# Second node phase (batch norm, layer norm, ELU, left/right projections): deeper software pipeline, doubled SBUF buffers and split semaphores

A Trainium2 kernel in raw Bass, reviewed for correctness before it was run.

## The reference

~~~python
import numpy as np
import jax
import jax.numpy as jnp
def _softmax(x, axis=-1):
    return jax.nn.softmax(x, axis=axis)
def _gelu(x):
    return jax.nn.gelu(x, approximate=True)
def _silu(x):
    return jax.nn.silu(x)
def _sigmoid(x):
    return jax.nn.sigmoid(x)
def _layernorm(x, axis=-1, eps=1e-05):
    m = jnp.mean(x, axis=axis, keepdims=True)
    v = jnp.var(x, axis=axis, keepdims=True)
    return (x - m) / jnp.sqrt(v + eps)
def _scatter_add(tgt, idx, src, axis=0):
    return tgt.at[idx].add(src)
def _segment_sum(src, seg, n):
    return jax.ops.segment_sum(src, seg, n)
kernel_name = 'mk_gnn_resnorm_d2_gnn_r32_78d33a'
def setup_inputs(seed: int=0):
    np.random.seed(seed)
    _w = jnp.asarray
    def _rec_inputs():
        import jax
        import jax.numpy as jnp
        _gk = jax.random.key(seed)
        x = -0.000202 + 1 * jax.random.normal(jax.random.fold_in(_gk, 1), (50000, 128), jnp.float32)
        src = jax.random.randint(jax.random.fold_in(_gk, 2), (50000,), 0, 50000, jnp.int32)
        dst = jax.random.randint(jax.random.fold_in(_gk, 3), (50000,), 0, 50000, jnp.int32)
        _o = jnp.argsort(dst, stable=True)
        src = src[_o]
        dst = dst[_o]
        edge_attr_2 = 0.000452788 + 0.999756 * jax.random.normal(jax.random.fold_in(_gk, 11), (50000, 2), jnp.float32)
        return (x, src, dst, edge_attr_2)
    x, src, dst, edge_attr_2 = _rec_inputs()
    def _L0_gnn_setup():
        import jax, jax.numpy as jnp
        import numpy as np
        N, E, D, H, O = (50000, 25000, 128, 128, 128)
        BN_EPS = 1e-05
        key = jax.random.key(seed)
        ks = jax.random.split(key, 6)
        x = jax.random.normal(ks[0], (N, D), dtype=jnp.float32)
        edge_index = jax.random.randint(ks[1], (2, E), 0, N, dtype=jnp.int64)
        W_msg = jax.random.normal(ks[2], (2 * D, H), dtype=jnp.float32) * (1.0 / np.sqrt(2 * D))
        b_msg = jnp.zeros((H,), dtype=jnp.float32)
        W_upd = jax.random.normal(ks[3], (D + H, O), dtype=jnp.float32) * (1.0 / np.sqrt(D + H))
        b_upd = jnp.zeros((O,), dtype=jnp.float32)
        prelu_a = jnp.full((1,), 0.25, dtype=jnp.float32)
        gamma = jnp.ones((O,), dtype=jnp.float32)
        beta = jnp.zeros((O,), dtype=jnp.float32)
        return {'x': x, 'edge_index': edge_index, 'W_msg': W_msg, 'b_msg': b_msg, 'W_upd': W_upd, 'b_upd': b_upd, 'prelu_a': prelu_a, 'gamma': gamma, 'beta': beta}
    _L0_gnn_all = _L0_gnn_setup()
    _L0_gnn_in = {k: v for k, v in _L0_gnn_all.items() if k in ('W_msg', 'b_msg', 'W_upd', 'b_upd', 'prelu_a', 'gamma', 'beta')}
    del _L0_gnn_all
    def _L1_gnn_setup():
        import jax, jax.numpy as jnp
        import numpy as np
        N, IN_DIM, HID, OUT_DIM, H, EDGE_DIM, E = (50000, 128, 128, 128, 4, 2, 25000)
        C = HID // H
        NEG_SLOPE = 0.2
        def _gatv2_encoder(x, edge_index, edge_attr, w_in, b_in, w_l, b_l, w_r, b_r, w_e, att, bias_conv, w_out, b_out):
            n = x.shape[0]
            h = jax.nn.elu(x @ w_in + b_in)
            x_l = (h @ w_l + b_l).reshape(n, H, C)
            x_r = (h @ w_r + b_r).reshape(n, H, C)
            loop = jnp.arange(n)
            src = jnp.concatenate([edge_index[0], loop])
            dst = jnp.concatenate([edge_index[1], loop])
            ea = jnp.concatenate([edge_attr, jnp.broadcast_to(edge_attr.mean(0), (n, edge_attr.shape[1]))], axis=0)
            e_feat = (ea @ w_e).reshape(-1, H, C)
            z = jax.nn.leaky_relu(x_l[src] + x_r[dst] + e_feat, NEG_SLOPE)
            alpha = jnp.einsum('ehc,hc->eh', z, att)
            m = jax.ops.segment_max(alpha, dst, num_segments=n)
            ex = jnp.exp(alpha - m[dst])
            s = jax.ops.segment_sum(ex, dst, num_segments=n)
            a = ex / s[dst]
            msg = x_l[src] * a[:, :, None]
            agg = jax.ops.segment_sum(msg, dst, num_segments=n).reshape(n, H * C)
            h2 = jax.nn.elu(agg + bias_conv)
            return h2 @ w_out + b_out
        key = jax.random.key(seed)
        ks = jax.random.split(key, 16)
        s_in = 1.0 / np.sqrt(IN_DIM)
        s_h = 1.0 / np.sqrt(HID)
        s_e = 1.0 / np.sqrt(EDGE_DIM)
        return {'x': jax.random.normal(ks[0], (N, IN_DIM), jnp.float32), 'edge_index': jax.random.randint(ks[1], (2, E), 0, N, jnp.int64), 'edge_attr': jax.random.normal(ks[2], (E, EDGE_DIM), jnp.float32), 'w_in': jax.random.normal(ks[3], (IN_DIM, HID), jnp.float32) * s_in, 'b_in': jnp.zeros((HID,), jnp.float32), 'w_l': jax.random.normal(ks[4], (HID, H * C), jnp.float32) * s_h, 'b_l': jnp.zeros((H * C,), jnp.float32), 'w_r': jax.random.normal(ks[5], (HID, H * C), jnp.float32) * s_h, 'b_r': jnp.zeros((H * C,), jnp.float32), 'w_e': jax.random.normal(ks[6], (EDGE_DIM, H * C), jnp.float32) * s_e, 'att': jax.random.normal(ks[7], (H, C), jnp.float32) * (1.0 / np.sqrt(C)), 'bias_conv': jnp.zeros((H * C,), jnp.float32), 'w_out': jax.random.normal(ks[8], (HID, OUT_DIM), jnp.float32) * s_h, 'b_out': jnp.zeros((OUT_DIM,), jnp.float32)}
    _L1_gnn_all = _L1_gnn_setup()
    _L1_gnn_in = {k: v for k, v in _L1_gnn_all.items() if k in ('w_in', 'b_in', 'w_l', 'b_l', 'w_r', 'b_r', 'w_e', 'att', 'bias_conv', 'w_out', 'b_out')}
    del _L1_gnn_all
    return {'x': x, 'src': src, 'dst': dst, 'edge_attr_2': edge_attr_2, 'L0_gnn_W_msg': _L0_gnn_in['W_msg'], 'L0_gnn_b_msg': _L0_gnn_in['b_msg'], 'L0_gnn_W_upd': _L0_gnn_in['W_upd'], 'L0_gnn_b_upd': _L0_gnn_in['b_upd'], 'L0_gnn_prelu_a': _L0_gnn_in['prelu_a'], 'L0_gnn_gamma': _L0_gnn_in['gamma'], 'L0_gnn_beta': _L0_gnn_in['beta'], 'L1_gnn_w_in': _L1_gnn_in['w_in'], 'L1_gnn_b_in': _L1_gnn_in['b_in'], 'L1_gnn_w_l': _L1_gnn_in['w_l'], 'L1_gnn_b_l': _L1_gnn_in['b_l'], 'L1_gnn_w_r': _L1_gnn_in['w_r'], 'L1_gnn_b_r': _L1_gnn_in['b_r'], 'L1_gnn_w_e': _L1_gnn_in['w_e'], 'L1_gnn_att': _L1_gnn_in['att'], 'L1_gnn_bias_conv': _L1_gnn_in['bias_conv'], 'L1_gnn_w_out': _L1_gnn_in['w_out'], 'L1_gnn_b_out': _L1_gnn_in['b_out']}
def reference(x, src, dst, edge_attr_2, L0_gnn_W_msg, L0_gnn_b_msg, L0_gnn_W_upd, L0_gnn_b_upd, L0_gnn_prelu_a, L0_gnn_gamma, L0_gnn_beta, L1_gnn_w_in, L1_gnn_b_in, L1_gnn_w_l, L1_gnn_b_l, L1_gnn_w_r, L1_gnn_b_r, L1_gnn_w_e, L1_gnn_att, L1_gnn_bias_conv, L1_gnn_w_out, L1_gnn_b_out):
    import jax
    import jax.numpy as jnp
    def _L0_gnn_ref(x, edge_index, W_msg, b_msg, W_upd, b_upd, prelu_a, gamma, beta):
        import jax, jax.numpy as jnp
        import numpy as np
        N, E, D, H, O = (50000, 25000, 128, 128, 128)
        BN_EPS = 1e-05
        src, dst = (edge_index[0], edge_index[1])
        n = x.shape[0]
        msg_in = jnp.concatenate([x[src], x[dst]], axis=-1)
        m = jax.nn.relu(msg_in @ W_msg + b_msg)
        agg = jax.ops.segment_sum(m, dst, num_segments=n)
        cnt = jax.ops.segment_sum(jnp.ones((m.shape[0],), m.dtype), dst, num_segments=n)
        agg = agg / jnp.maximum(cnt, 1.0)[:, None]
        h = jnp.concatenate([x, agg], axis=-1) @ W_upd + b_upd
        h = jnp.where(h >= 0, h, prelu_a[0] * h)
        mean = jnp.mean(h, axis=0)
        var = jnp.mean(jnp.square(h - mean), axis=0)
        out = (h - mean) * jax.lax.rsqrt(var + BN_EPS) * gamma + beta
        return out
    def _L1_gnn_ref(x, edge_index, edge_attr, w_in, b_in, w_l, b_l, w_r, b_r, w_e, att, bias_conv, w_out, b_out):
        import jax, jax.numpy as jnp
        import numpy as np
        N, IN_DIM, HID, OUT_DIM, H, EDGE_DIM, E = (50000, 128, 128, 128, 4, 2, 25000)
        C = HID // H
        NEG_SLOPE = 0.2
        def _gatv2_encoder(x, edge_index, edge_attr, w_in, b_in, w_l, b_l, w_r, b_r, w_e, att, bias_conv, w_out, b_out):
            n = x.shape[0]
            h = jax.nn.elu(x @ w_in + b_in)
            x_l = (h @ w_l + b_l).reshape(n, H, C)
            x_r = (h @ w_r + b_r).reshape(n, H, C)
            loop = jnp.arange(n)
            src = jnp.concatenate([edge_index[0], loop])
            dst = jnp.concatenate([edge_index[1], loop])
            ea = jnp.concatenate([edge_attr, jnp.broadcast_to(edge_attr.mean(0), (n, edge_attr.shape[1]))], axis=0)
            e_feat = (ea @ w_e).reshape(-1, H, C)
            z = jax.nn.leaky_relu(x_l[src] + x_r[dst] + e_feat, NEG_SLOPE)
            alpha = jnp.einsum('ehc,hc->eh', z, att)
            m = jax.ops.segment_max(alpha, dst, num_segments=n)
            ex = jnp.exp(alpha - m[dst])
            s = jax.ops.segment_sum(ex, dst, num_segments=n)
            a = ex / s[dst]
            msg = x_l[src] * a[:, :, None]
            agg = jax.ops.segment_sum(msg, dst, num_segments=n).reshape(n, H * C)
            h2 = jax.nn.elu(agg + bias_conv)
            return h2 @ w_out + b_out
        return _gatv2_encoder(x, edge_index, edge_attr, w_in, b_in, w_l, b_l, w_r, b_r, w_e, att, bias_conv, w_out, b_out)
    edge_index = jnp.stack([src, dst])
    x = _layernorm(x + _L0_gnn_ref(x, edge_index, L0_gnn_W_msg, L0_gnn_b_msg, L0_gnn_W_upd, L0_gnn_b_upd, L0_gnn_prelu_a, L0_gnn_gamma, L0_gnn_beta), axis=-1)
    x = _layernorm(x + _L1_gnn_ref(x, edge_index, edge_attr_2, L1_gnn_w_in, L1_gnn_b_in, L1_gnn_w_l, L1_gnn_b_l, L1_gnn_w_r, L1_gnn_b_r, L1_gnn_w_e, L1_gnn_att, L1_gnn_bias_conv, L1_gnn_w_out, L1_gnn_b_out), axis=-1)
    return x
_drawn_inputs = setup_inputs
def setup_inputs(seed=0):
    import zlib
    import numpy as np
    out = dict(_drawn_inputs(seed))
    spreads = {'L0_gnn_b_msg': (0.0, 0.1),
     'L0_gnn_b_upd': (0.0, 0.1),
     'L0_gnn_gamma': (1.0, 0.2),
     'L0_gnn_beta': (0.0, 0.1),
     'L1_gnn_b_in': (0.0, 0.1),
     'L1_gnn_b_l': (0.0, 0.1),
     'L1_gnn_b_r': (0.0, 0.8),
     'L1_gnn_bias_conv': (0.0, 0.1),
     'L1_gnn_b_out': (0.0, 0.1)}
    factors = {}
    for name, (base, spread) in spreads.items():
        noise = np.random.default_rng([zlib.crc32(name.encode()), seed]).standard_normal(out[name].shape)
        drawn = base * np.exp(spread * noise) if base else spread * noise
        out[name] = jnp.asarray(drawn.astype(out[name].dtype))
    for name, factor in factors.items():
        out[name] = (out[name] * factor).astype(out[name].dtype)
    return out
~~~

## The kernel before

This version passed the check below.

Parts that the change does not touch are left out, as marked.

~~~python
from contextlib import ExitStack
import concourse.bass as bass
from concourse import mybir
from concourse.alu_op_type import AluOpType as ALU
P = 128
D = 128
HEADS, C = 4, 32
TILES = 4
G = P * TILES
ROW3 = D + HEADS
ROWA = ROW3 + HEADS
BIG = 1.0e30
SKIP = 1 << 20
EPS = 1.0e-5
SLOPE = 0.2
LN_LINKS = 13
PARTS = 3
PAIRS = PARTS * PARTS
F32, I32, BF16 = mybir.dt.float32, mybir.dt.int32, mybir.dt.bfloat16
ACT = mybir.ActivationFunctionType
AX = mybir.AxisListType
def group_rows(table, g, width):
# ... lines 23 to 95 left out
def build(nc, x, src_col, dst_col, next_col, dst_row, next_row, prev_row, before_row, ea_row,
          W_msg, b_msg, W_upd, b_upd, prelu_a, gamma, beta,
          w_in, b_in, w_l, b_l, w_r, b_r, w_e, att, bias_conv, w_out, b_out, out, n_nodes, n_edges):
    NP = x.shape[0]
    GROUPS = NP // G
    EG = dst_row.shape[0]
    ET = EG * TILES
    VALID = n_nodes - (GROUPS - 1) * G
    assert GROUPS % 2 == 0 and EG % 2 == 0 and VALID % TILES == 0 and VALID > 0
    HALF = GROUPS // 2
    EHALF = EG // 2
    def scratch(name, shape):
        return nc.dram_tensor(name, shape, F32, kind="Internal").ap()
# ... lines 109 to 115 left out
    ea_parts = nc.dram_tensor("ea_parts", (EG, PAIRS * 2, G), BF16, kind="Internal").ap()
    we_parts = nc.dram_tensor("we_parts", (3, 2, D), BF16, kind="Internal").ap()
    top = ExitStack()
    with top:
        def sb(name, shape, dt=F32, ctx=top):
            return ctx.enter_context(nc.sbuf_tensor(name, shape, dt))
        def pb(name, shape=(P, G), ctx=top):
            return ctx.enter_context(nc.psum_tensor(name, list(shape), F32))
        def sem(name):
            return top.enter_context(nc.semaphore(name))
# ... lines 126 to 153 left out
        with ExitStack() as ctx:
# ... lines 155 to 218 left out
            def _(act):
# ... lines 220 to 225 left out
                for h in range(HEADS):
                    act.dma_start(attb[h * C:(h + 1) * C, h:h + 1], att[h:h + 1, :].rearrange("o c -> c o")).then_inc(att_in, 16)
                act.wait_ge(zeros, 3)
                for g in range(GROUPS):
                    act.dma_start(group_rows(sums1, g, ROWA), zero1[:, :, :]).then_inc(cleared, 16)
                act.wait_ge(att_in, 16 * HEADS)
            @block.gpsimd
            def _(pool):
                nc.gpsimd.memset(ident[:, :], 0.0).then_inc(id0, 1)
                pool.wait_ge(id0, 1)
                nc.gpsimd.affine_select(out=ident[:, :], in_=ident[:, :], compare_op=ALU.not_equal, fill=1.0, base=0,
# ... lines 237 to 239 left out
            def _(pe):
                pe.wait_ge(sum_ready, 1)
                nc.tensor.matmul(ps[0:2, 0:1], eas[:, :], ones_col[0:EG, :], start=True, stop=True).then_inc(mean_sum, 1)
                pe.wait_ge(mean_ready, 1)
                nc.tensor.matmul(ps[:, 1:2], we[:, :], emean[:, :], start=True, stop=True).then_inc(ebias_ready, 1)
            @block.vector
            def _(dve):
# ... lines 247 to 254 left out
                nc.vector.memset(ones_col[:, :], 1.0).then_inc(zeros, 1)
                nc.vector.memset(attb[:, :], 0.0).then_inc(att0, 1)
                dve.wait_ge(loaded, 16 * n_loads)
                dve.wait_ge(bias_in, 16 * 10)
# ... lines 259 to 286 left out
                dve.wait_ge(mean_sum, 1)
                nc.vector.tensor_scalar(emean[:, :], ps[0:2, 0:1], 1.0 / n_edges, None, ALU.mult).then_inc(mean_ready, 1)
                chain(nc.vector.tensor_tensor(bz, bl, br, ALU.add))
                chain(nc.vector.tensor_scalar(binm1, bin_, -1.0, None, ALU.add))
# ... lines 291 to 295 left out
        with ExitStack() as ctx:
# ... lines 297 to 322 left out
            def _(sp):
                def group(i, u):
# ... lines 325 to 327 left out
                    sp.dma_start(drow[u][:, :], dst_row[bass.ds(g, 1), :].rearrange("o q -> (o q)").partition_broadcast(P)
                                 ).then_inc(rows_in[u], 16)
                    sp.dma_start(frow[u][:, :], masks[bass.ds(g, 1), 2, :]).then_inc(rows_in[u], 16)
                run_groups(sp, group, EG)
            @block.gpsimd
            def _(pool):
                def hold(sem_, value):
                    need(pool, sem_, value, gate)
                def gather(i, u):
# ... lines 337 to 343 left out
                    for j in range(2):
                        for k in reversed(range(TILES)):
                            pool.indirect_dma_start(
                                out=xe[u][:, j, k, :], out_offset=None, in_=x,
                                in_offset=bass.IndirectOffsetOnAxis(ap=gidx[u][:, j, k:k + 1], axis=0)).then_inc(gathered[u], 16)
                def scatter(i, u):
                    g = i * 2 + u
# ... lines 351 to 370 left out
            def _(pe):
                pe.wait_ge(init, 1)
                def group(i, u):
# ... lines 374 to 383 left out
                    pe.wait_ge(xT_ready[1], g + 1)
                    nc.tensor.matmul(ps_m[:, :], wm[:, 1, :], xT[1][:, :], start=False, stop=True).then_inc(m_ps, 1)
                    pe.wait_ge(m_sb, g + 1)
                    need(pe, u_sb, g)
# ... lines 388 to 392 left out
                    pe.wait_ge(u_sb, g + 1)
                    pe.wait_ge(rows_in[u], (i + 1) * 32)
                    need(pe, osum_ready[1 - u], i + u)
                    for n, k in enumerate(reversed(range(TILES))):
# ... lines 397 to 399 left out
                        nc.tensor.matmul(ps_a[k][:, 0:D + 1], frow[u][:, k * P:(k + 1) * P], carry[(n + 1) % 2][:, :],
                                         start=False, stop=True).then_inc(agg_ps, 1)
                run_groups(pe, group, EG)
            @block.scalar
            def _(act):
                def group(i, u):
                    g = i * 2 + u
                    act.wait_ge(gathered_t[0][u], i + 1)
                    need(act, m_ps, g)
                    nc.scalar.activation(xT[0][:, :], ps_x[0][:, :], ACT.Copy).then_inc(xT_ready[0], 1)
                    act.wait_ge(m_ps, g + 1)
                    need(act, u_ps, g)
                    nc.scalar.activation(mT[:, :], ps_m[:, :], ACT.Relu, bias=bmsg).then_inc(m_sb, 1)
                    for n, k in enumerate(reversed(range(TILES))):
                        act.wait_ge(agg_ps, g * TILES + (n + 1))
                        nc.scalar.activation(carry[n % 2][:, :], ps_a[k][0:1, 0:D + 1], ACT.Copy).then_inc(carry_ready, 1)
                run_groups(act, group, EG)
            @block.vector
            def _(dve):
# ... lines 419 to 423 left out
                def group(i, u):
                    g = i * 2 + u
                    dve.wait_ge(rows_in[u], (i + 1) * 32)
                    need(dve, agg_ps, (g - 1) * TILES)
                    nc.vector.tensor_tensor(same[u][:, :, :], drow[u][:, :].rearrange("p (k q) -> p k q", k=TILES),
# ... lines 429 to 443 left out
        with ExitStack() as ctx:
# ... lines 445 to 455 left out
            def _(sp):
                def group(i, u):
                    g = i * 2 + u
                    need(sp, h_ps, g - 1, gate_sp)
                    sp.dma_start(xn[u][:, :, :], group_rows(x, g, D)).then_inc(rows_in[u], 16)
                    sp.dma_start(sn[u][:, :, :], group_rows(sums0, g, D)).then_inc(rows_in[u], 16)
                run_groups(sp, group, GROUPS)
            @block.gpsimd
            def _(pool):
                def group(i, u):
                    g = i * 2 + u
                    pool.wait_ge(h_sb, g + 1)
                    pool.sem_inc(gate, 1)
                    pool.dma_start(h_t[:, bass.ds(g * G, G)], hT[u][:, :]).then_inc(stored[u], 16)
                run_groups(pool, group, GROUPS)
                for u in range(2):
                    pool.wait_ge(stored[u], 16 * HALF)
            @block.tensor
            def _(pe):
                def group(i, u):
                    g = i * 2 + u
                    pe.wait_ge(rows_in[u], (i + 1) * 32)
                    need(pe, xt_sb, g - 1)
                    for k in range(TILES):
# ... lines 480 to 490 left out
            def _(act):
                def group(i, u):
                    g = i * 2 + u
                    act.wait_ge(xt_ps, g + 1)
                    need(act, h_ps, g)
                    nc.scalar.activation(xT[:, :], ps_x[u][:, :], ACT.Copy).then_inc(xt_sb, 1)
                    act.wait_ge(h_ps, g + 1)
                    need(act, h_sb, g)
                    nc.scalar.activation(hb[:, :], ps_h[u][:, :], ACT.Identity, bias=bupd).then_inc(hb_sb, 1)
                run_groups(act, group, GROUPS)
            @block.vector
            def _(dve):
                def group(i, u, valid=P):
                    g = i * 2 + u
                    dve.wait_ge(hb_sb, g + 1)
                    nc.vector.tensor_scalar(neg[:, :], hb[:, :], 0.0, alpha, ALU.min, ALU.mult).then_inc(neg_sb, 1)
                    dve.wait_ge(neg_sb, g + 1)
                    need(dve, stored[u], i * 16)
                    nc.vector.scalar_tensor_tensor(hT[u][:, :], hb[:, :], 0.0, neg[:, :], ALU.max, ALU.add).then_inc(h_sb, 1)
                    dve.wait_ge(h_sb, g + 1)
                    dve.sem_inc(gate_dve, 1)
                    if valid == P:
                        nc.vector.bn_stats(bn[:, bass.ds(g, 1), :].rearrange("p o s -> p (o s)"), hT[u][:, :]).then_inc(stat, 1)
                    else:
                        for k in range(TILES):
                            last = nc.vector.bn_stats(bn[:, g + k, :], hT[u][:, k * P:k * P + valid])
                        last.then_inc(stat, 1)
                for u in range(2):
                    group(0, u)
                with dve.Fori(1, HALF - 1) as i:
                    for u in range(2):
                        group(i, u)
                group(HALF - 1, 0)
                group(HALF - 1, 1, VALID // TILES)
                n = [0]
                def chain(ins):
                    n[0] += 1
                    ins.then_inc(bn_step, 1)
                    dve.wait_ge(bn_step, n[0])
                dve.wait_ge(stat, GROUPS)
                chain(nc.vector.bn_aggr(bnmv[:, :], bn[:, :, :].rearrange("p g s -> p (g s)")))
                for link in inv_sqrt_steps(nc, bn_scale, bnmv[:, 1:2], cols2[:, 5:6]):
                    chain(link())
                chain(nc.vector.tensor_tensor(bn_scale, bn_scale, gam, ALU.mult))
                chain(nc.vector.tensor_tensor(bn_shift, bnmv[:, 0:1], bn_scale, ALU.mult))
                chain(nc.vector.tensor_tensor(bn_shift, bet, bn_shift, ALU.subtract))
        with ExitStack() as ctx:
            xn = [sb(f"xn2{u}", [P, TILES, D], F32, ctx) for u in range(2)]
            hT = [sb(f"hT2{u}", [P, G], F32, ctx) for u in range(2)]
            yT = sb("yT", [P, G], F32, ctx)
            r = [sb(f"r2{u}", [P, TILES, D], F32, ctx) for u in range(2)]
            x1 = [sb(f"x1{u}", [P, TILES, D], F32, ctx) for u in range(2)]
            x1T = sb("x1T", [P, G], F32, ctx)
            ex, lin, el = sb("ex2", [P, G], F32, ctx), sb("lin2", [P, G], F32, ctx), sb("el2", [P, G], F32, ctx)
            zb, zs = sb("zb", [P, G], F32, ctx), sb("zs", [P, G], F32, ctx)
            xl = [sb(f"xlo{u}", [P, TILES, ROW3], F32, ctx) for u in range(2)]
            xr = [sb(f"xro{u}", [P, TILES, D], F32, ctx) for u in range(2)]
            stats = sb("st2", [P, TILES, 6], F32, ctx)
            mv = [sb(f"mv2{u}", [P, TILES, 2], F32, ctx) for u in range(2)]
            tiny = [sb(f"ty2{u}", [P, 3, TILES], F32, ctx) for u in range(2)]
            ps_y = [pb(f"ps_y{u}", ctx=ctx) for u in range(2)]
            ps_t, ps_h, ps_z = pb("ps_t", ctx=ctx), pb("ps_h", ctx=ctx), pb("ps_z", ctx=ctx)
            ps_l, ps_r, ps_s = pb("ps_l", ctx=ctx), pb("ps_r", ctx=ctx), pb("ps_s", ctx=ctx)
            rows_in = sem2("n2_in")
            st_x1, st_l, st_r = sem2("n2_st_x1"), sem2("n2_st_l"), sem2("n2_st_r")
            yt, y_ps, r_sb, nrm, x1_sb, x1t_ps, x1t_sb, h_ps = (sem("n2_" + s) for s in
                ("yt", "y_ps", "r_sb", "nrm", "x1_sb", "x1t_ps", "x1t_sb", "h_ps"))
            ex_sb, lin_sb, el_sb, lr_ps, z_ps, z_sb, s_ps, l_sb, r2_sb = (sem("n2_" + s) for s in
                ("ex_sb", "lin_sb", "el_sb", "lr_ps", "z_ps", "z_sb", "s_ps", "l_sb", "r2_sb"))
            zb_sb, stat_sb, mv_sb, dstep = sem("n2_zb"), sem("n2_stat"), sem("n2_mv"), sem("n2_step")
            block = ctx.enter_context(nc.Block())
            @block.sync
            def _(sp):
                def load(i, u):
                    g = i * 2 + u
                    need(sp, r_sb, g - 1, gate_sp)
                    need(sp, yt, g - 1, gate_sp)
                    sp.dma_start(hT[u][:, :], h_t[:, bass.ds(g * G, G)]).then_inc(rows_in[u], 16)
                    sp.dma_start(xn[u][:, :, :], group_rows(x, g, D)).then_inc(rows_in[u], 16)
                def store_x1(i, u):
                    g = i * 2 + u
                    need(sp, x1_sb, g + 1, gate_sp)
                    sp.dma_start(group_rows(x1_t, g, D), x1[u][:, :, :]).then_inc(st_x1[u], 16)
                def store_lr(i, u):
                    g = i * 2 + u
                    need(sp, r2_sb, g + 1, gate_sp)
                    sp.dma_start(group_rows(xr_t, g, D), xr[u][:, :, :]).then_inc(st_r[u], 16)
                    need(sp, l_sb, g * 2 + 2, gate_sp)
                    sp.dma_start(group_rows(xl_t, g, ROW3), xl[u][:, :, :]).then_inc(st_l[u], 16)
                run_stages(sp, [(load, 0), (store_x1, 3), (store_lr, 4)], GROUPS)
                for u in range(2):
                    for s in (st_x1[u], st_l[u], st_r[u]):
                        sp.wait_ge(s, 16 * HALF)
            @block.gpsimd
            def _(pool):
                def normalise(i, u):
                    g = i * 2 + u
                    need(pool, nrm, g + 1, gate)
                    need(pool, st_x1[u], i * 16, gate)
                    need(pool, x1t_ps, g - 1, gate)
                    for k in range(TILES):
                        last = nc.gpsimd.tensor_scalar(x1[u][:, k, :], r[u][:, k, :], tiny[u][:, 0, k:k + 1],
                                                       tiny[u][:, 1, k:k + 1], ALU.mult, ALU.add)
                    last.then_inc(x1_sb, 1)
                run_stages(pool, [(normalise, 2)], GROUPS)
            @block.tensor
            def _(pe):
                def turn_y(i, u):
                    g = i * 2 + u
                    pe.wait_ge(yt, g + 1)
                    need(pe, r_sb, g - 1)
                    for k in range(TILES):
                        last = nc.tensor.transpose(ps_y[u][:, k * P:(k + 1) * P], yT[:, k * P:(k + 1) * P], ident[:, :])
                    last.then_inc(y_ps, 1)
                def turn_x1(i, u):
                    g = i * 2 + u
                    pe.wait_ge(x1_sb, g + 1)
                    need(pe, x1t_sb, g)
                    for k in range(TILES):
                        last = nc.tensor.transpose(ps_t[:, k * P:(k + 1) * P], x1[u][:, k, :], ident[:, :])
                    last.then_inc(x1t_ps, 1)
                def hidden(i, u):
                    g = i * 2 + u
                    pe.wait_ge(x1t_sb, g + 1)
                    need(pe, lin_sb, g)
                    nc.tensor.matmul(ps_h[:, :], win[:, :], x1T[:, :], start=True, stop=True).then_inc(h_ps, 1)
                def left_right(i, u):
                    g = i * 2 + u
                    pe.wait_ge(el_sb, g + 1)
                    need(pe, zb_sb, g)
                    nc.tensor.matmul(ps_z[:, :], wsum[:, :], el[:, :], start=True, stop=True).then_inc(z_ps, 1)
                    need(pe, l_sb, g * 2)
                    for k in range(TILES):
                        nc.tensor.matmul(ps_l[:, k * D:(k + 1) * D], el[:, k * P:(k + 1) * P], wlr[:, 0, :], start=True, stop=True)
                    need(pe, r2_sb, g)
                    for k in range(TILES):
                        last = nc.tensor.matmul(ps_r[:, k * D:(k + 1) * D], el[:, k * P:(k + 1) * P], wlr[:, 1, :],
                                                start=True, stop=True)
                    last.then_inc(lr_ps, 1)
                def scores(i, u):
                    g = i * 2 + u
                    pe.wait_ge(z_sb, g + 1)
                    for k in range(TILES):
                        last = nc.tensor.matmul(ps_s[:, k * HEADS:(k + 1) * HEADS], zs[:, k * P:(k + 1) * P], attb[:, :],
                                                start=True, stop=True)
                    last.then_inc(s_ps, 1)
                run_stages(pe, [(turn_y, 0), (turn_x1, 2), (left_right, 3), (hidden, 2), (scores, 3)], GROUPS)
            @block.scalar
            def _(act):
                def batch_norm(i, u):
                    g = i * 2 + u
                    act.wait_ge(rows_in[u], (i + 1) * 32)
                    need(act, y_ps, g)
                    nc.scalar.activation(yT[:, :], hT[u][:, :], ACT.Identity, bias=bn_shift, scale=bn_scale).then_inc(yt, 1)
                def exponentials(i, u):
                    g = i * 2 + u
                    act.wait_ge(h_ps, g + 1)
                    need(act, el_sb, g)
                    nc.scalar.activation(ex[:, :], ps_h[:, :], ACT.Exp, bias=bin_).then_inc(ex_sb, 1)
                def copy_x1t(i, u):
                    g = i * 2 + u
                    act.wait_ge(x1t_ps, g + 1)
                    need(act, h_ps, g)
                    nc.scalar.activation(x1T[:, :], ps_t[:, :], ACT.Copy).then_inc(x1t_sb, 1)
                def with_bias(i, u):
                    g = i * 2 + u
                    act.wait_ge(z_ps, g + 1)
                    need(act, z_sb, g)
                    nc.scalar.activation(zb[:, :], ps_z[:, :], ACT.Identity, bias=bself).then_inc(zb_sb, 1)
                def results(i, u):
                    g = i * 2 + u
                    act.wait_ge(lr_ps, g + 1)
                    need(act, st_l[u], i * 16)
                    nc.scalar.activation(xl[u][:, :, 0:D], ps_l[:, :].rearrange("p (k d) -> p k d", k=TILES), ACT.Copy
                                         ).then_inc(l_sb, 1)
                    need(act, st_r[u], i * 16)
                    nc.scalar.activation(xr[u][:, :, :], ps_r[:, :].rearrange("p (k d) -> p k d", k=TILES), ACT.Copy
                                         ).then_inc(r2_sb, 1)
                    act.wait_ge(s_ps, g + 1)
                    nc.scalar.activation(xl[u][:, :, D:ROW3], ps_s[:, 0:TILES * HEADS].rearrange("p (k h) -> p k h", k=TILES),
                                         ACT.Copy).then_inc(l_sb, 1)
                run_stages(act, [(batch_norm, 0), (exponentials, 3), (copy_x1t, 2), (with_bias, 3), (results, 3)], GROUPS)
            @block.vector
            def _(dve):
                def linear(i, u):
                    g = i * 2 + u
                    dve.wait_ge(ex_sb, g + 1)
                    need(dve, el_sb, g)
                    nc.vector.tensor_scalar(lin[:, :], ps_h[:, :], binm1, -1.0, ALU.add, ALU.max).then_inc(lin_sb, 1)
                def elu(i, u):
                    g = i * 2 + u
                    dve.wait_ge(lin_sb, g + 1)
                    need(dve, lr_ps, g)
                    nc.vector.scalar_tensor_tensor(el[:, :], ex[:, :], 1.0, lin[:, :], ALU.min, ALU.add).then_inc(el_sb, 1)
                def residual(i, u):
                    g = i * 2 + u
                    dve.wait_ge(y_ps, g + 1)
                    dve.wait_ge(rows_in[u], (i + 1) * 32)
                    need(dve, x1_sb, g - 1)
                    nc.vector.tensor_tensor(r[u][:, :, :], xn[u][:, :, :], ps_y[u][:, :].rearrange("p (k d) -> p k d", k=TILES),
                                            ALU.add).then_inc(r_sb, 1)
                def leak(i, u):
                    g = i * 2 + u
                    dve.wait_ge(zb_sb, g + 1)
                    need(dve, s_ps, g)
                    nc.vector.scalar_tensor_tensor(zs[:, :], zb[:, :], SLOPE, zb[:, :], ALU.mult, ALU.max).then_inc(z_sb, 1)
                stat, aggregate, t = norm_stages(nc, dve, gate_dve, r, r_sb, stats, mv, tiny, stat_sb, mv_sb, dstep, x1_sb, nrm)
                run_stages(dve, [(t[0], 1), (linear, 3), (t[1], 1), (elu, 3), (t[2], 1), (residual, 0), (t[3], 1), (stat[0], 0),
                                 (t[4], 1), (stat[1], 0), (t[5], 1), (stat[2], 0), (t[6], 1), (stat[3], 0), (t[7], 1),
                                 (leak, 3), (t[8], 1), (aggregate, 0), (t[9], 1), (t[10], 1), (t[11], 1), (t[12], 1)], GROUPS)
        with ExitStack() as ctx:
            gidx = [sb(f"gidxa{u}", [P, 2, TILES], I32, ctx) for u in range(2)]
            sidx = [sb(f"sidxa{u}", [P, TILES], I32, ctx) for u in range(2)]
            gl = [sb(f"gl{u}", [P, TILES, ROW3], F32, ctx) for u in range(2)]
            gr = [sb(f"gr{u}", [P, TILES, D], F32, ctx) for u in range(2)]
            drow = [sb(f"drowa{u}", [P, G], I32, ctx) for u in range(2)]
            frow = [sb(f"frowa{u}", [1, G], F32, ctx) for u in range(2)]
            reset = [sb(f"reset{u}", [HEADS, 2, G], F32, ctx) for u in range(2)]
            ea = [sb(f"ea{u}", [PAIRS * 2, G], BF16, ctx) for u in range(2)]
            same = [sb(f"samea{u}", [P, TILES, P], F32, ctx) for u in range(2)]
            zr = sb("zr", [P, TILES, D], F32, ctx)
            eT = sb("eT", [P, G], F32, ctx)
            zb, zT = sb("zba", [P, G], F32, ctx), sb("zT", [P, G], F32, ctx)
            run = sb("run", [HEADS, G], F32, ctx)
            mx = [sb(f"mx{u}", [HEADS, G + 1], F32, ctx) for u in range(2)]
            off = sb("off", [HEADS, G], F32, ctx)
            dcar = sb("dcar", [HEADS, TILES], F32, ctx)
            ecar = sb("ecar", [1, TILES * HEADS], F32, ctx)
            ecx = [sb(f"ecx{u}", [1, TILES, ROW3], F32, ctx) for u in range(2)]
            pay = [sb(f"pay{u}", [P, TILES, ROW3], F32, ctx) for u in range(2)]
            carry = [sb(f"carrya{j}", [1, ROW3], F32, ctx) for j in range(2)]
            carrs = sb("carrs", [1, ROW3], F32, ctx)
            osum = [sb(f"osuma{u}", [P, TILES, ROWA], F32, ctx) for u in range(2)]
            ps_z, ps_al, ps_t = pb("psa_z", ctx=ctx), pb("psa_al", ctx=ctx), pb("psa_t", ctx=ctx)
            ps_e = pb("psa_e", ctx=ctx)
            ps_a = [pb(f"psa_a{k}", ctx=ctx) for k in range(TILES)]
            WE, WM, WC = 0, TILES * HEADS, 2 * TILES * HEADS
            gidx_set, sidx_set = sem2("a_gidx_set"), sem2("a_sidx_set")
            gathered, scattered, rows_in = sem2("a_gathered"), sem2("a_scattered"), sem2("a_rows_in")
            z_ps, z_sb, al_ps, off_sb, mx_sb, t_ps = (sem("a_" + s) for s in ("z_ps", "z_sb", "al_ps", "off_sb", "mx_sb", "t_ps"))
            e_ps, e_sb, zr_sb = sem("a_e_ps"), sem("a_e_sb"), sem("a_zr")
            w_sb, ecar_sb, ecx_sb, pay_sb, max_out = (sem("a_" + s) for s in ("w_sb", "ecar_sb", "ecx_sb", "pay_sb", "max_out"))
            same_ready, agg_ps, carry_ready, carry_scaled = sem2("a_same"), sem("a_agg_ps"), sem("a_carry"), sem("a_carrs")
            osum_ready, run_sb, dcar_sb = sem2("a_osum"), sem("a_run"), sem("a_dcar")
            init, zb_sb = sem("a_init"), sem("a_zb")
            block = ctx.enter_context(nc.Block())
            @block.sync
            def _(sp):
                def group(i, u):
# ... lines 740 to 743 left out
                    sp.dma_start(drow[u][:, :], dst_row[bass.ds(g, 1), :].rearrange("o q -> (o q)").partition_broadcast(P)
                                 ).then_inc(rows_in[u], 16)
                    sp.dma_start(frow[u][:, :], masks[bass.ds(g, 1), 2, :]).then_inc(rows_in[u], 16)
                    sp.dma_start(reset[u][:, :, :], masks[bass.ds(g, 1), 0:2, :].rearrange("o j q -> (o j) q").partition_broadcast(HEADS)
                                 ).then_inc(rows_in[u], 16)
                    sp.dma_start(ea[u][:, :], ea_parts[bass.ds(g, 1), :, :].rearrange("o j q -> (o j) q")).then_inc(rows_in[u], 16)
                run_groups(sp, group, EG)
            @block.gpsimd
            def _(pool):
                def hold(sem_, value):
                    need(pool, sem_, value, gate)
                def gather(i, u):
# ... lines 756 to 761 left out
                    for table, rows, j in ((xl_t, gl, 0), (xr_t, gr, 1)):
                        for k in range(TILES):
                            pool.indirect_dma_start(
                                out=rows[u][:, k, :], out_offset=None, in_=table,
                                in_offset=bass.IndirectOffsetOnAxis(ap=gidx[u][:, j, k:k + 1], axis=0)).then_inc(gathered[u], 16)
                def scatter(i, u):
                    g = i * 2 + u
# ... lines 769 to 781 left out
            def _(pe):
                pe.wait_ge(init, 1)
                def edge_term(i, u):
                    g = i * 2 + u
                    pe.wait_ge(rows_in[u], (i + 1) * 64)
                    need(pe, e_sb, g)
                    nc.tensor.matmul(ps_e[:, :], we18[:, :], ea[u][:, :], start=True, stop=True).then_inc(e_ps, 1)
                def turn(i, u):
                    g = i * 2 + u
                    pe.wait_ge(zr_sb, g + 1)
                    need(pe, zb_sb, g)
                    for k in range(TILES):
                        last = nc.tensor.transpose(ps_z[:, k * P:(k + 1) * P], zr[:, k, :], ident[:, :])
                    last.then_inc(z_ps, 1)
                def scores(i, u):
                    g = i * 2 + u
                    pe.wait_ge(z_sb, g + 1)
                    need(pe, off_sb, g)
                    nc.tensor.matmul(ps_al[0:HEADS, :], attb[:, :], zT[:, :], start=True, stop=True).then_inc(al_ps, 1)
                def turn_back(i, u):
                    g = i * 2 + u
# ... lines 803 to 815 left out
                def sums(n):
                    k = TILES - 1 - n
                    def stage(i, u):
# ... lines 819 to 825 left out
                        nc.tensor.matmul(ps_a[k][:, 0:ROW3], frow[u][:, k * P:(k + 1) * P], carrs[:, :],
                                         start=False, stop=True).then_inc(agg_ps, 1)
                    return stage
                run_stages(pe, [(edge_term, 0), (sums(0), 1), (turn, 0), (sums(1), 1), (sums(2), 1), (scores, 0),
                                (sums(3), 1), (turn_back, 0)], EG)
            @block.scalar
            def _(act):
                def edge_term(i, u):
                    g = i * 2 + u
                    act.wait_ge(e_ps, g + 1)
                    need(act, zb_sb, g)
                    nc.scalar.activation(eT[:, :], ps_e[:, :], ACT.Identity, bias=bz).then_inc(e_sb, 1)
                def results(i, u):
                    g = i * 2 + u
                    for n, k in enumerate(reversed(range(TILES))):
# ... lines 841 to 843 left out
                def weights(i, u):
# ... lines 845 to 847 left out
                    nc.scalar.activation(pay[u][:, :, D:ROW3], ps_t[:, WE:WE + TILES * HEADS].rearrange("p (k h) -> p k h", k=TILES),
                                         ACT.Exp).then_inc(w_sb, 1)
                    need(act, ecx_sb, g)
                    nc.scalar.activation(ecar[:, :], ps_t[0:1, WC:WC + TILES * HEADS], ACT.Exp).then_inc(ecar_sb, 1)
                    need(act, scattered[u], i * (16 * TILES))
                    nc.scalar.activation(osum[u][:, :, ROW3:ROWA], ps_t[:, WM:WM + TILES * HEADS].rearrange("p (k h) -> p k h", k=TILES),
                                         ACT.Copy).then_inc(max_out, 1)
                run_stages(act, [(edge_term, 0), (results, 1), (weights, 0)], EG)
            @block.vector
            def _(dve):
# ... lines 858 to 862 left out
                def add_rows(i, u):
                    g = i * 2 + u
                    dve.wait_ge(gathered[u], (i + 1) * (16 * 2 * TILES))
                    need(dve, z_ps, g)
                    nc.vector.tensor_tensor(zr[:, :, :], gl[u][:, :, 0:D], gr[u][:, :, :], ALU.add).then_inc(zr_sb, 1)
                def compare(i, u):
                    g = i * 2 + u
                    dve.wait_ge(rows_in[u], (i + 1) * 64)
                    need(dve, agg_ps, (g - 1) * TILES)
                    nc.vector.tensor_tensor(same[u][:, :, :], drow[u][:, :].rearrange("p (k q) -> p k q", k=TILES),
                                            dstf[:, bass.ds(g * TILES, TILES)].unsqueeze(2).broadcast_to([P, TILES, P]),
                                            ALU.is_equal).then_inc(same_ready[u], 1)
                def leak(i, u):
                    g = i * 2 + u
                    dve.wait_ge(z_ps, g + 1)
                    dve.wait_ge(e_sb, g + 1)
                    need(dve, z_sb, g)
                    nc.vector.tensor_tensor(zb[:, :], eT[:, :], ps_z[:, :], ALU.add).then_inc(zb_sb, 1)
                    dve.wait_ge(zb_sb, g + 1)
                    need(dve, al_ps, g)
                    nc.vector.scalar_tensor_tensor(zT[:, :], zb[:, :], SLOPE, zb[:, :], ALU.mult, ALU.max).then_inc(z_sb, 1)
                def running_maximum(i, u):
                    g = i * 2 + u
                    dve.wait_ge(al_ps, g + 1)
                    nc.vector.tensor_tensor_scan(run[:, ::-1], reset[u][:, 0, ::-1], ps_al[0:HEADS, ::-1], mx[1 - u][:, 0:1],
                                                 ALU.add, ALU.max).then_inc(run_sb, 1)
                def maxima(i, u):
                    g = i * 2 + u
# ... lines 891 to 900 left out
                    dve.wait_ge(dcar_sb, g * 2 + 1)
                    nc.vector.tensor_scalar(dcar[:, :], dcar[:, :], 0.0, None, ALU.min).then_inc(dcar_sb, 1)
                def payload(i, u):
                    g = i * 2 + u
# ... lines 905 to 915 left out
                    nc.vector.tensor_copy(ecx[u][:, :, D:ROW3], e2).then_inc(ecx_sb, 1)
                def scale(n):
                    def stage(i, u):
                        g = i * 2 + u
# ... lines 920 to 935 left out
        with ExitStack() as ctx:
# ... lines 937 to 960 left out
            def _(sp):
                def load(i, u):
                    g = i * 2 + u
                    need(sp, a1_sb, g - 1, gate_sp)
                    need(sp, a2_sb, g - 1, gate_sp)
                    need(sp, xb_sb, g - 1, gate_sp)
                    sp.dma_start(sn[u][:, :, :], group_rows(sums1, g, ROWA)).then_inc(rows_in[u], 16)
                    sp.dma_start(ln[u][:, :, :], group_rows(xl_t, g, ROW3)).then_inc(rows_in[u], 16)
                    sp.dma_start(x1[u][:, :, :], group_rows(x1_t, g, D)).then_inc(rows_in[u], 16)
                def store(i, u):
                    g = i * 2 + u
                    need(sp, o_sb, g + 1, gate_sp)
                    sp.dma_start(group_rows(out, g, D), o[u][:, :, :]).then_inc(stored[u], 16)
                run_stages(sp, [(load, 0), (store, 5)], GROUPS)
                for u in range(2):
                    sp.wait_ge(stored[u], 16 * HALF)
            @block.gpsimd
            def _(pool):
                def with_bias(i, u):
                    g = i * 2 + u
                    need(pool, rows_in[u], (i + 1) * 48, gate)
                    need(pool, r_sb, g - 1, gate)
                    nc.gpsimd.tensor_tensor(xb[u][:, :, :], x1[u][:, :, :], bout[:, :].unsqueeze(1).broadcast_to([P, TILES, D]),
                                            ALU.add).then_inc(xb_sb, 1)
                def weigh_edges(i, u):
                    g = i * 2 + u
# ... lines 987 to 994 left out
            def _(pe):
                def project(i, u):
                    g = i * 2 + u
                    pe.wait_ge(el_sb, g + 1)
                    need(pe, r_sb, g - 1)
                    for k in range(TILES):
# ... lines 1001 to 1096 left out
_WEIGHTS = ["L0_gnn_W_msg", "L0_gnn_b_msg", "L0_gnn_W_upd", "L0_gnn_b_upd", "L0_gnn_prelu_a", "L0_gnn_gamma", "L0_gnn_beta",
            "L1_gnn_w_in", "L1_gnn_b_in", "L1_gnn_w_l", "L1_gnn_b_l", "L1_gnn_w_r", "L1_gnn_b_r", "L1_gnn_w_e", "L1_gnn_att",
            "L1_gnn_bias_conv", "L1_gnn_w_out", "L1_gnn_b_out"]
def kernel(**inputs):
# ... lines 1101 to 1126 left out
    args = [nc.dram_tensor("in_" + k, a.shape, mybir.dt.from_np(a.dtype), kind="ExternalInput").ap() for k, a in arrays.items()]
    out = nc.dram_tensor("out", (n_pad, D), F32, kind="ExternalOutput").ap()
# ... lines 1129 to 1132 left out
~~~

## The change

The change lets the five engines of the second node phase run further apart, so that fewer of them stall on a neighbour inside one trip. `yT`, `ex`, `el`, `zb` and `zs` become two-slot buffers, and their reuse waits relax from the previous group to the one before it. The combined stages `left_right` and `results` are split into `self_scores`, `left`, `right` and `copy_left`, `copy_right`, `copy_scores`, each with its own semaphore. The two loads also get separate semaphores, and the stage delays are re-spaced so that most waits are met by work from an earlier trip.

~~~diff
--- before.py
+++ after.py
@@ -536,49 +536,50 @@
                 chain(nc.vector.tensor_tensor(bn_shift, bet, bn_shift, ALU.subtract))
         with ExitStack() as ctx:
             xn = [sb(f"xn2{u}", [P, TILES, D], F32, ctx) for u in range(2)]
             hT = [sb(f"hT2{u}", [P, G], F32, ctx) for u in range(2)]
-            yT = sb("yT", [P, G], F32, ctx)
+            yT = [sb(f"yT{u}", [P, G], F32, ctx) for u in range(2)]
             r = [sb(f"r2{u}", [P, TILES, D], F32, ctx) for u in range(2)]
             x1 = [sb(f"x1{u}", [P, TILES, D], F32, ctx) for u in range(2)]
             x1T = sb("x1T", [P, G], F32, ctx)
-            ex, lin, el = sb("ex2", [P, G], F32, ctx), sb("lin2", [P, G], F32, ctx), sb("el2", [P, G], F32, ctx)
-            zb, zs = sb("zb", [P, G], F32, ctx), sb("zs", [P, G], F32, ctx)
+            lin = sb("lin2", [P, G], F32, ctx)
+            ex, el, zb, zs = ([sb(f"{name}{u}", [P, G], F32, ctx) for u in range(2)] for name in ("ex2", "el2", "zb", "zs"))
             xl = [sb(f"xlo{u}", [P, TILES, ROW3], F32, ctx) for u in range(2)]
             xr = [sb(f"xro{u}", [P, TILES, D], F32, ctx) for u in range(2)]
             stats = sb("st2", [P, TILES, 6], F32, ctx)
             mv = [sb(f"mv2{u}", [P, TILES, 2], F32, ctx) for u in range(2)]
             tiny = [sb(f"ty2{u}", [P, 3, TILES], F32, ctx) for u in range(2)]
             ps_y = [pb(f"ps_y{u}", ctx=ctx) for u in range(2)]
             ps_t, ps_h, ps_z = pb("ps_t", ctx=ctx), pb("ps_h", ctx=ctx), pb("ps_z", ctx=ctx)
             ps_l, ps_r, ps_s = pb("ps_l", ctx=ctx), pb("ps_r", ctx=ctx), pb("ps_s", ctx=ctx)
-            rows_in = sem2("n2_in")
+            h_in, x_in = sem2("n2_h_in"), sem2("n2_x_in")
             st_x1, st_l, st_r = sem2("n2_st_x1"), sem2("n2_st_l"), sem2("n2_st_r")
             yt, y_ps, r_sb, nrm, x1_sb, x1t_ps, x1t_sb, h_ps = (sem("n2_" + s) for s in
                 ("yt", "y_ps", "r_sb", "nrm", "x1_sb", "x1t_ps", "x1t_sb", "h_ps"))
-            ex_sb, lin_sb, el_sb, lr_ps, z_ps, z_sb, s_ps, l_sb, r2_sb = (sem("n2_" + s) for s in
-                ("ex_sb", "lin_sb", "el_sb", "lr_ps", "z_ps", "z_sb", "s_ps", "l_sb", "r2_sb"))
+            ex_sb, lin_sb, el_sb, l_ps, r_ps, z_ps, z_sb, s_ps, l_sb, r2_sb, s_sb = (sem("n2_" + s) for s in
+                ("ex_sb", "lin_sb", "el_sb", "l_ps", "r_ps", "z_ps", "z_sb", "s_ps", "l_sb", "r2_sb", "s_sb"))
             zb_sb, stat_sb, mv_sb, dstep = sem("n2_zb"), sem("n2_stat"), sem("n2_mv"), sem("n2_step")
             block = ctx.enter_context(nc.Block())
             @block.sync
             def _(sp):
                 def load(i, u):
                     g = i * 2 + u
+                    need(sp, yt, g - 1, gate_sp)
+                    sp.dma_start(hT[u][:, :], h_t[:, bass.ds(g * G, G)]).then_inc(h_in[u], 16)
                     need(sp, r_sb, g - 1, gate_sp)
-                    need(sp, yt, g - 1, gate_sp)
-                    sp.dma_start(hT[u][:, :], h_t[:, bass.ds(g * G, G)]).then_inc(rows_in[u], 16)
-                    sp.dma_start(xn[u][:, :, :], group_rows(x, g, D)).then_inc(rows_in[u], 16)
+                    sp.dma_start(xn[u][:, :, :], group_rows(x, g, D)).then_inc(x_in[u], 16)
                 def store_x1(i, u):
                     g = i * 2 + u
                     need(sp, x1_sb, g + 1, gate_sp)
                     sp.dma_start(group_rows(x1_t, g, D), x1[u][:, :, :]).then_inc(st_x1[u], 16)
                 def store_lr(i, u):
                     g = i * 2 + u
                     need(sp, r2_sb, g + 1, gate_sp)
                     sp.dma_start(group_rows(xr_t, g, D), xr[u][:, :, :]).then_inc(st_r[u], 16)
-                    need(sp, l_sb, g * 2 + 2, gate_sp)
+                    need(sp, l_sb, g + 1, gate_sp)
+                    need(sp, s_sb, g + 1, gate_sp)
                     sp.dma_start(group_rows(xl_t, g, ROW3), xl[u][:, :, :]).then_inc(st_l[u], 16)
-                run_stages(sp, [(load, 0), (store_x1, 3), (store_lr, 4)], GROUPS)
+                run_stages(sp, [(load, 0), (store_x1, 4), (store_lr, 7)], GROUPS)
                 for u in range(2):
                     for s in (st_x1[u], st_l[u], st_r[u]):
                         sp.wait_ge(s, 16 * HALF)
             @block.gpsimd
@@ -591,17 +592,17 @@
                     for k in range(TILES):
                         last = nc.gpsimd.tensor_scalar(x1[u][:, k, :], r[u][:, k, :], tiny[u][:, 0, k:k + 1],
                                                        tiny[u][:, 1, k:k + 1], ALU.mult, ALU.add)
                     last.then_inc(x1_sb, 1)
-                run_stages(pool, [(normalise, 2)], GROUPS)
+                run_stages(pool, [(normalise, 0)], GROUPS)
             @block.tensor
             def _(pe):
                 def turn_y(i, u):
                     g = i * 2 + u
                     pe.wait_ge(yt, g + 1)
                     need(pe, r_sb, g - 1)
                     for k in range(TILES):
-                        last = nc.tensor.transpose(ps_y[u][:, k * P:(k + 1) * P], yT[:, k * P:(k + 1) * P], ident[:, :])
+                        last = nc.tensor.transpose(ps_y[u][:, k * P:(k + 1) * P], yT[u][:, k * P:(k + 1) * P], ident[:, :])
                     last.then_inc(y_ps, 1)
                 def turn_x1(i, u):
                     g = i * 2 + u
                     pe.wait_ge(x1_sb, g + 1)
@@ -613,64 +614,77 @@
                     g = i * 2 + u
                     pe.wait_ge(x1t_sb, g + 1)
                     need(pe, lin_sb, g)
                     nc.tensor.matmul(ps_h[:, :], win[:, :], x1T[:, :], start=True, stop=True).then_inc(h_ps, 1)
-                def left_right(i, u):
+                def self_scores(i, u):
                     g = i * 2 + u
                     pe.wait_ge(el_sb, g + 1)
                     need(pe, zb_sb, g)
-                    nc.tensor.matmul(ps_z[:, :], wsum[:, :], el[:, :], start=True, stop=True).then_inc(z_ps, 1)
-                    need(pe, l_sb, g * 2)
-                    for k in range(TILES):
-                        nc.tensor.matmul(ps_l[:, k * D:(k + 1) * D], el[:, k * P:(k + 1) * P], wlr[:, 0, :], start=True, stop=True)
+                    nc.tensor.matmul(ps_z[:, :], wsum[:, :], el[u][:, :], start=True, stop=True).then_inc(z_ps, 1)
+                def left(i, u):
+                    g = i * 2 + u
+                    need(pe, l_sb, g)
+                    for k in range(TILES):
+                        last = nc.tensor.matmul(ps_l[:, k * D:(k + 1) * D], el[u][:, k * P:(k + 1) * P], wlr[:, 0, :],
+                                                start=True, stop=True)
+                    last.then_inc(l_ps, 1)
+                def right(i, u):
+                    g = i * 2 + u
                     need(pe, r2_sb, g)
                     for k in range(TILES):
-                        last = nc.tensor.matmul(ps_r[:, k * D:(k + 1) * D], el[:, k * P:(k + 1) * P], wlr[:, 1, :],
+                        last = nc.tensor.matmul(ps_r[:, k * D:(k + 1) * D], el[u][:, k * P:(k + 1) * P], wlr[:, 1, :],
                                                 start=True, stop=True)
-                    last.then_inc(lr_ps, 1)
+                    last.then_inc(r_ps, 1)
                 def scores(i, u):
                     g = i * 2 + u
                     pe.wait_ge(z_sb, g + 1)
-                    for k in range(TILES):
-                        last = nc.tensor.matmul(ps_s[:, k * HEADS:(k + 1) * HEADS], zs[:, k * P:(k + 1) * P], attb[:, :],
+                    need(pe, s_sb, g)
+                    for k in range(TILES):
+                        last = nc.tensor.matmul(ps_s[:, k * HEADS:(k + 1) * HEADS], zs[u][:, k * P:(k + 1) * P], attb[:, :],
                                                 start=True, stop=True)
                     last.then_inc(s_ps, 1)
-                run_stages(pe, [(turn_y, 0), (turn_x1, 2), (left_right, 3), (hidden, 2), (scores, 3)], GROUPS)
+                run_stages(pe, [(scores, 6), (turn_y, 1), (self_scores, 5), (left, 5), (turn_x1, 3), (right, 5), (hidden, 3)], GROUPS)
             @block.scalar
             def _(act):
                 def batch_norm(i, u):
                     g = i * 2 + u
-                    act.wait_ge(rows_in[u], (i + 1) * 32)
-                    need(act, y_ps, g)
-                    nc.scalar.activation(yT[:, :], hT[u][:, :], ACT.Identity, bias=bn_shift, scale=bn_scale).then_inc(yt, 1)
+                    act.wait_ge(h_in[u], (i + 1) * 16)
+                    need(act, y_ps, g - 1)
+                    nc.scalar.activation(yT[u][:, :], hT[u][:, :], ACT.Identity, bias=bn_shift, scale=bn_scale).then_inc(yt, 1)
                 def exponentials(i, u):
                     g = i * 2 + u
                     act.wait_ge(h_ps, g + 1)
-                    need(act, el_sb, g)
-                    nc.scalar.activation(ex[:, :], ps_h[:, :], ACT.Exp, bias=bin_).then_inc(ex_sb, 1)
+                    need(act, el_sb, g - 1)
+                    nc.scalar.activation(ex[u][:, :], ps_h[:, :], ACT.Exp, bias=bin_).then_inc(ex_sb, 1)
                 def copy_x1t(i, u):
                     g = i * 2 + u
                     act.wait_ge(x1t_ps, g + 1)
                     need(act, h_ps, g)
                     nc.scalar.activation(x1T[:, :], ps_t[:, :], ACT.Copy).then_inc(x1t_sb, 1)
                 def with_bias(i, u):
                     g = i * 2 + u
                     act.wait_ge(z_ps, g + 1)
-                    need(act, z_sb, g)
-                    nc.scalar.activation(zb[:, :], ps_z[:, :], ACT.Identity, bias=bself).then_inc(zb_sb, 1)
-                def results(i, u):
-                    g = i * 2 + u
-                    act.wait_ge(lr_ps, g + 1)
+                    need(act, z_sb, g - 1)
+                    nc.scalar.activation(zb[u][:, :], ps_z[:, :], ACT.Identity, bias=bself).then_inc(zb_sb, 1)
+                def copy_left(i, u):
+                    g = i * 2 + u
+                    act.wait_ge(l_ps, g + 1)
                     need(act, st_l[u], i * 16)
                     nc.scalar.activation(xl[u][:, :, 0:D], ps_l[:, :].rearrange("p (k d) -> p k d", k=TILES), ACT.Copy
                                          ).then_inc(l_sb, 1)
+                def copy_right(i, u):
+                    g = i * 2 + u
+                    act.wait_ge(r_ps, g + 1)
                     need(act, st_r[u], i * 16)
                     nc.scalar.activation(xr[u][:, :, :], ps_r[:, :].rearrange("p (k d) -> p k d", k=TILES), ACT.Copy
                                          ).then_inc(r2_sb, 1)
+                def copy_scores(i, u):
+                    g = i * 2 + u
                     act.wait_ge(s_ps, g + 1)
                     nc.scalar.activation(xl[u][:, :, D:ROW3], ps_s[:, 0:TILES * HEADS].rearrange("p (k h) -> p k h", k=TILES),
-                                         ACT.Copy).then_inc(l_sb, 1)
-                run_stages(act, [(batch_norm, 0), (exponentials, 3), (copy_x1t, 2), (with_bias, 3), (results, 3)], GROUPS)
+                                         ACT.Copy).then_inc(s_sb, 1)
+                run_stages(act, [(exponentials, 4), (batch_norm, 0), (copy_scores, 6), (with_bias, 5), (copy_left, 5), (copy_x1t, 3),
+                                 (copy_right, 5)], GROUPS)
             @block.vector
             def _(dve):
                 def linear(i, u):
                     g = i * 2 + u
@@ -679,26 +693,26 @@
                     nc.vector.tensor_scalar(lin[:, :], ps_h[:, :], binm1, -1.0, ALU.add, ALU.max).then_inc(lin_sb, 1)
                 def elu(i, u):
                     g = i * 2 + u
                     dve.wait_ge(lin_sb, g + 1)
-                    need(dve, lr_ps, g)
-                    nc.vector.scalar_tensor_tensor(el[:, :], ex[:, :], 1.0, lin[:, :], ALU.min, ALU.add).then_inc(el_sb, 1)
+                    need(dve, r_ps, g - 1)
+                    nc.vector.scalar_tensor_tensor(el[u][:, :], ex[u][:, :], 1.0, lin[:, :], ALU.min, ALU.add).then_inc(el_sb, 1)
                 def residual(i, u):
                     g = i * 2 + u
                     dve.wait_ge(y_ps, g + 1)
-                    dve.wait_ge(rows_in[u], (i + 1) * 32)
+                    dve.wait_ge(x_in[u], (i + 1) * 16)
                     need(dve, x1_sb, g - 1)
                     nc.vector.tensor_tensor(r[u][:, :, :], xn[u][:, :, :], ps_y[u][:, :].rearrange("p (k d) -> p k d", k=TILES),
                                             ALU.add).then_inc(r_sb, 1)
                 def leak(i, u):
                     g = i * 2 + u
                     dve.wait_ge(zb_sb, g + 1)
-                    need(dve, s_ps, g)
-                    nc.vector.scalar_tensor_tensor(zs[:, :], zb[:, :], SLOPE, zb[:, :], ALU.mult, ALU.max).then_inc(z_sb, 1)
+                    need(dve, s_ps, g - 1)
+                    nc.vector.scalar_tensor_tensor(zs[u][:, :], zb[u][:, :], SLOPE, zb[u][:, :], ALU.mult, ALU.max).then_inc(z_sb, 1)
                 stat, aggregate, t = norm_stages(nc, dve, gate_dve, r, r_sb, stats, mv, tiny, stat_sb, mv_sb, dstep, x1_sb, nrm)
-                run_stages(dve, [(t[0], 1), (linear, 3), (t[1], 1), (elu, 3), (t[2], 1), (residual, 0), (t[3], 1), (stat[0], 0),
-                                 (t[4], 1), (stat[1], 0), (t[5], 1), (stat[2], 0), (t[6], 1), (stat[3], 0), (t[7], 1),
-                                 (leak, 3), (t[8], 1), (aggregate, 0), (t[9], 1), (t[10], 1), (t[11], 1), (t[12], 1)], GROUPS)
+                run_stages(dve, [(t[0], 2), (linear, 4), (t[1], 2), (elu, 4), (t[2], 2), (residual, 1), (t[3], 2), (stat[0], 1),
+                                 (t[4], 2), (stat[1], 1), (t[5], 2), (stat[2], 1), (t[6], 2), (stat[3], 1), (t[7], 2),
+                                 (leak, 5), (t[8], 2), (aggregate, 1), (t[9], 2), (t[10], 2), (t[11], 2), (t[12], 2)], GROUPS)
         with ExitStack() as ctx:
             gidx = [sb(f"gidxa{u}", [P, 2, TILES], I32, ctx) for u in range(2)]
             sidx = [sb(f"sidxa{u}", [P, TILES], I32, ctx) for u in range(2)]
             gl = [sb(f"gl{u}", [P, TILES, ROW3], F32, ctx) for u in range(2)]
~~~

## The check

The check is the build for the chip, then a run in the instruction-level simulator with its race detector on. The run must end, and the outputs must be finite and agree with the reference within bounds. The ways it can end:

A. it passes
B. a data race: two accesses to the same memory (SBUF, PSUM or DRAM) that nothing orders, a PSUM bank conflict among them
C. a semaphore race: a wait that different increments can meet, or an increment or clear that is not ordered with a wait and can change what the wait sees
D. deadlock or hang: instructions wait on each other for ever, whether the build finds the cycle, the simulator stops, or the run times out
E. NaN or inf turns up in an output or on the way
F. wrong values: finite, but they differ from the reference by more than the check allows
G. a read of memory that was never written or still holds another tile's data, or an access out of bounds
H. the build refuses the kernel: no space, an operand or instruction that the hardware rules do not allow, or a check of the builder such as low-precision accumulation
I. the chip stops the program with an error

## The review, before the run

Notation: group g uses slot u = g % 2, and a stage with delay d handles group T-d in trip T. `run_stages`, `need` and `norm_stages` are not shown.

**Doubled buffers.** Each reuse wait must name group g-2.
- `yT[u]`: `need(act, y_ps, g - 1)` means `turn_y(g-2)` has finished. Safe.
- `ex[u]`: `need(act, el_sb, g - 1)` means `elu(g-2)` has read it. `elu(g)` sees fresh data because `linear(g)` waited for `ex_sb` earlier on the same engine.
- `el[u]` has three readers, `self_scores`, `left` and `right`. `need(dve, r_ps, g - 1)` waits for `right(g-2)`, the last of the three in PE order. The Trainium skill's PSUM page says matmuls complete in program order, so this one count covers all three. `left` and `right` do not wait on `el_sb`, but they follow `self_scores` of the same group, which does.
- `zb[u]` is guarded by `z_sb >= g-1`, and `zs[u]` by `s_ps >= g-1`. Both are right.

**Buffers left single.** `lin` keeps `need(dve, el_sb, g)` and `x1T` keeps `need(act, h_ps, g)`. Both still name group g-1, as one slot requires.

**PSUM.** Eight tensors of 2 KiB per partition fill eight banks, one each.
- `ps_l`, `ps_r`, `ps_s` and `ps_z` are rewritten only after `l_sb`, `r2_sb`, `s_sb` and `zb_sb` reach g. The new `need(pe, s_sb, g)` replaces the cover that `l_sb >= g * 2` used to give `ps_s`.
- `ps_h`: `linear` waits for `ex_sb`, so ACT and DVE do not read the bank together. `hidden(g)` waits for `lin_sb >= g`.
- `ps_t` keeps its one-group guard, and `ps_y` its two-slot guard.

**Output rows.** `copy_scores` has no `st_l` wait. `copy_left(g)` runs in ACT trip g+5 and `copy_scores(g)` in trip g+6, so the earlier `need(act, st_l[u], i * 16)` already covers both column ranges. `store_lr` waits for `r2_sb`, `l_sb` and `s_sb` at g+1. `l_sb` now counts one per group, and all three uses were changed to match.

**DMA semaphores.** The next `h_in[u]` load is issued only after `yt >= g-1`, which follows the ACT wait on the earlier load. `x_in[u]` is protected the same way by `r_sb`. No slot has two loads in flight, so each multiple of 16 has one meaning. The three store semaphores have the same closed loop. With 98 groups each slot counts to 49 × 16 = 784.

**Deadlock.** Aligning trips across engines, the same-trip edges are:
- `load` to `batch_norm`
- `turn_y` to `residual`
- `turn_x1` to `copy_x1t` to `hidden`
- `exponentials` to `linear` to `hidden`
- `self_scores` to `with_bias` to `leak`
- `left`, `right` and `scores` to their copies
- `store_lr(T-7)` to `copy_left(T-5)` and `copy_right(T-5)`

SP has no same-trip input. `load(T)` needs `residual(T-2)` from DVE trip T-1, and `store_lr(T-7)` needs copies from ACT trips T-2 and T-1. `hidden` is last on PE, `exponentials` first on ACT, and `linear` early on DVE. No edge points back, so the order is acyclic. `normalise(g)` needs `store_x1(g-2)` from SP trip g+2 and the norm steps of DVE trip g+2. `turn_x1(g)` consumes it in PE trip g+3.

**Build.** SBUF grows by five 2 KiB slots per partition, about 10 KiB, to under 50 KiB for the phase buffers. Four semaphores are added; a rough total is about 160 against the 256 on the core, of which some are reserved. The eleven names unpack from eleven strings. No use of `lr_ps`, the old `rows_in` or an unindexed doubled buffer remains in the phase.

**Numerics.** The operations and their operands are unchanged.

**Least trusted place.** The hidden `run_stages` must handle a depth of 7 and a lone delay of 0. Delay 5 already works in the last phase, and odd delays already worked here.

A 0.87, B 0.04, C 0.02, D 0.03, E 0.005, F 0.01, G 0.005, H 0.015, I 0.005

Forecast: A.

## The result

The version passed the check.

## Why

The version passed. No run with a part left out is shown, so the hypothetical slips below are not run. Group g uses slot u = g % 2, and a stage with delay d handles group T-d in trip T.

**Doubled buffers.** Each relaxed wait names group g-2, the slot's previous user. `batch_norm(g)` writes `yT[u]` behind `need(act, y_ps, g - 1)`, so `turn_y(g-2)` has finished reading. With the same relaxed count but a single `yT`, `batch_norm(1)` could overwrite it while `turn_y(0)` was still reading. `ex`, `zb` and `zs` follow the same pattern with `el_sb`, `z_sb` and `s_ps`.

`el[u]` has three PE readers. `need(dve, r_ps, g - 1)` names `right`, the last of the three for a group. `lin` and `x1T` stayed single, and their waits kept the count g.

**The split of `l_sb`.** It used to count two per group and now counts one. All three places changed together: `need(pe, l_sb, g)`, `need(sp, l_sb, g + 1, gate_sp)`, and the increment in `copy_scores`, which moved to `s_sb`. Had `left` kept `g * 2`, `left(1)` would wait for `l_sb` at 2. Only `copy_left(1)` can supply that, and it waits for `l_ps` at 2, which `left(1)` itself must raise. PE would stop at group 1.

**Output rows.** `copy_scores` has no `st_l` wait. `copy_left(g)` runs in ACT trip g+5 with `need(act, st_l[u], i * 16)`, and `copy_scores(g)` in trip g+6, so the earlier wait covers both column ranges. `store_lr` waits for `l_sb` and `s_sb` at g+1 before it reads `xl[u]`.

**Split loads.** `h_in[u]` rises by 16 per use of the slot and `batch_norm` waits for `(i + 1) * 16`. The next `hT[u]` load waits for `yt >= g-1`, so only one load per slot is in flight. The Trainium skill's DMA page asks for this, one semaphore per in-flight slot. An old `(i + 1) * 32` would have hung: `batch_norm(0)` would need the slot's second load, which needs `batch_norm(0)`.

**PSUM.** The eight tensors fill eight banks. Each rewrite waits for the previous drain. `linear` waits for `ex_sb`, so ACT and DVE do not read `ps_h` together. `need(pe, s_sb, g)` replaces the cover that the old `l_sb` count gave `ps_s`.

**Order of trips.** Apart from `normalise`, every wait printed for this phase points to an earlier trip or to a same-trip stage that does not wait back. `normalise` is alone on its engine at delay 0, so its trip number lags: `normalise(g)` waits for the norm steps of DVE trip g+2 and for `store_x1(g-2)` of SP trip g+2, and `turn_x1(g)` needs it in PE trip g+3. `hidden(g)` in PE trip g+3 needs `copy_x1t(g)` and `linear(g-1)`, both of that trip. `copy_x1t(g)` needs `turn_x1(g)`, earlier on PE. `linear(g-1)` needs `exponentials(g-1)`, which needs `hidden(g-1)` of PE trip g+2. `copy_left(g)` needs `store_lr(g-2)` of SP trip g+5, which needs ACT copies of trips g+3 and g+4.

**Layer norm.** `residual`, all the `stat` and `t` stages and `aggregate` each moved by one trip, and the DVE list kept its order. Their spacing is therefore as in the version that passed.

The evidence does not settle which waits are indispensable, since some are also implied by other chains. The bodies of `run_stages`, `need` and `norm_stages`, and any counts kept on `gate`, `gate_sp` and `gate_dve`, are left out; for them the pass is the only evidence.

## On a chip

The pass does not show that the deeper pipeline is faster on a chip: `normalise` on GpSimd reads SBUF while `elu` on the Vector engine takes two SBUF inputs, and the Trainium skill's SBUF page says such a pair contends for a shared port, one blocking the other. No chip run is shown, so correct results under real engine timing are also open.

## The review in hindsight

The forecast was right. Two steps decided it. The first took each doubled buffer and asked whether its wait names group g-2: "Each reuse wait must name group g-2." The second listed the same-trip edges between engines and found none pointing back. The review also saw that `copy_scores` borrows the `st_l` wait of `copy_left` one ACT trip earlier, the least obvious cover in the change.

One small gap is real. `store_lr` gained a further `need(..., gate_sp)`, and the two gated waits in `load` changed order. The review did not mention the gate semaphores or say that their counts could not be checked from the code printed. It also did not note that the layer-norm stages all moved by the same one trip, which is the visible reason that their hidden guards still fit.

## What to carry to other kernels

When a buffer goes from one slot to two, check that its reuse wait moves from group g-1 to g-2, and that buffers left single keep the old count. When a semaphore is split, recount every wait on it, because a leftover multiple of the old rate can make a stage wait for itself. When stage delays change, write the trip of each producer and consumer and check that the waits, those on the same or a later trip above all, form no cycle; a wait dropped from one stage needs a named earlier stage on that engine, or a named chain of other waits, that still covers it.
